# A change to a kernel

A Trainium2 kernel in raw Bass. Each change is traced through the code before it is run; then its result is given, and at the end why.

## The inputs

From the reference program:

~~~python
kernel_name = 'mk_flamingo_gated_d4_seqx_r8_f1e2d4'
~~~

The reference program's inputs, by name, type and shape:

~~~text
x: float32 [8, 128, 256]
ctx_2048: float32 [8, 128, 256]
mask_BxS2_ff1: float32 [8, 128]
g_xattn: float32 [4]
g_ffn: float32 [4]
L0_xattn_wq: float32 [256, 256]
L0_xattn_bq: float32 [256]
L0_xattn_wkv: float32 [512, 256]
L0_xattn_bkv: float32 [512]
L0_xattn_wp: float32 [256, 256]
L0_xattn_bp: float32 [256]
L0_ffn_W_router: float32 [256, 8]
L0_ffn_W_gate: float32 [256, 688]
L0_ffn_W_up: float32 [256, 688]
L0_ffn_W_down: float32 [688, 256]
L0_ffn_sA_gate: float32 [256, 8]
L0_ffn_sB_gate: float32 [8, 688]
L0_ffn_sA_up: float32 [256, 8]
L0_ffn_sB_up: float32 [8, 688]
L0_ffn_sA_down: float32 [688, 8]
L0_ffn_sB_down: float32 [8, 256]
L0_ffn_A_gate: float32 [8, 256, 8]
L0_ffn_B_gate: float32 [8, 8, 688]
L0_ffn_A_up: float32 [8, 256, 8]
L0_ffn_B_up: float32 [8, 8, 688]
L0_ffn_A_down: float32 [8, 688, 8]
L0_ffn_B_down: float32 [8, 8, 256]
L0_ffn_expert_bias: float32 [8]
L1_xattn_Wq: float32 [256, 256]
L1_xattn_bq: float32 [256]
L1_xattn_Wkv: float32 [256, 512]
L1_xattn_bkv: float32 [512]
L1_xattn_Wp: float32 [256, 256]
L1_xattn_bp: float32 [256]
L1_ffn_w1: float32 [704, 256]
L1_ffn_w2: float32 [704, 256]
L1_ffn_w3: float32 [256, 704]
L2_ffn_gate_w: float32 [16, 256]
L2_ffn_w_gate: float32 [16, 256, 176]
L2_ffn_w_up: float32 [16, 256, 176]
L2_ffn_w_down: float32 [16, 176, 256]
L2_ffn_ws_gate: float32 [256, 352]
L2_ffn_ws_up: float32 [256, 352]
L2_ffn_ws_down: float32 [352, 256]
L3_xattn_Wq: float32 [256, 256]
L3_xattn_bq: float32 [256]
L3_xattn_Wk: float32 [256, 256]
L3_xattn_bk: float32 [256]
L3_xattn_Wv: float32 [256, 256]
L3_xattn_bv: float32 [256]
L3_xattn_Wqf: float32 [64, 16]
L3_xattn_Wkf: float32 [64, 16]
L3_xattn_Wo: float32 [256, 256]
L3_xattn_bo: float32 [256]
L3_ffn_weight: float32 [256, 256]
L3_ffn_scale: float32 [256]
L3_ffn_expert_masks: float32 [32, 256, 256]
L3_ffn_router_w: float32 [32, 256]
~~~

## The kernel

This version passes the check below. Parts that the changes do not touch are left out, as marked.

~~~python
from contextlib import ExitStack
import concourse.bass as bass
from concourse import mybir
ALU = mybir.AluOpType
ACT = mybir.ActivationFunctionType
AX = mybir.AxisListType
F32 = mybir.dt.float32
BF16 = mybir.dt.bfloat16
FP16 = mybir.dt.float16
I32 = mybir.dt.int32
P = 128
NB = 8
S = 128
D = 256
DC = D // P
T = NB * S
# ... lines 17 to 22 stand in the diff
Q_MIN = 1e-8
E0, R0, F0 = 8, 8, 688
# ... lines 25 to 28 left out
E2, I2, CAP, IS2 = 16, 176, 128, 352
IH = I2 // 2
SLOTS = E2 * CAP
FD = 64
E3 = 32
# ... lines 34 to 38 left out
class Ring:
    def __init__(self, banks, full, evacuated):
        self.banks, self.full, self.evacuated = banks, full, evacuated
        self.filled = self.taken = 0
    def claim(self, pe, ahead=0):
        n = self.filled + ahead
        if n >= len(self.banks):
            pe.wait_ge(self.evacuated, n - len(self.banks) + 1)
        return self.banks[n % len(self.banks)]
    def fill(self, last_matmul):
        last_matmul.then_inc(self.full, 1)
        self.filled += 1
        return self.filled
    def take(self, eng):
        eng.wait_ge(self.full, self.taken + 1)
        self.taken += 1
        return self.banks[(self.taken - 1) % len(self.banks)]
    def release(self, last_read):
        last_read.then_inc(self.evacuated, 1)
        return self.taken
# ... lines 59 to 70 left out
        self.ap, self.at = ap, 0
    def tile(self, shape, dt=F32):
        n = 1
        for d in shape:
            n *= d
        size = (n * (4 if dt in (F32, I32) else 2) + 3) // 4
        v = self.ap[:, self.at:self.at + size]
        self.at += size
        assert self.at <= self.ap.shape[1], (self.at, self.ap.shape)
        if dt != F32:
            v = v.bitcast(dt)
        if len(shape) > 1:
            names = [f"d{i}" for i in range(len(shape))]
            v = v.rearrange(f"p ({' '.join(names)}) -> p {' '.join(names)}",
                            **{k: d for k, d in zip(names[1:], shape[1:])})
        return v
def bc(ap, shape):
    return ap.to_broadcast(shape)
def build(nc, A, out):
    ctx = ExitStack()
    with ctx:
        sems = {}
        def sig(name):
            if name not in sems:
                sems[name] = ctx.enter_context(nc.semaphore(name))
            return sems[name]
        def sb(name, shape, dt=F32):
            return ctx.enter_context(nc.sbuf_tensor(name, [P] + shape, dt))[...]
# ... lines 99 to 104 stand in the diff
        X = sb("X", [NB, D])
        xn = sb("xn", [NB, D])
# ... lines 107 to 113 stand in the diff
        identf = sb("identf", [P])
# ... lines 115 to 119 left out
        mask8 = sb("mask8", [8])
# ... lines 121 to 128 left out
        gates_raw = sb("gates_raw", [8])
# ... lines 130 to 134 left out
        q8 = sb("q8", [3, NB])
        am = sb("am", [P])
        qs = sb("qs", [P])
        qr = sb("qr", [P])
# ... lines 139 to 145 left out
        wfn = sb("wfn", [2, P])
# ... lines 147 to 156 left out
        w_q0, w_kv0, w_p0 = a.tile([DC, D]), a.tile([2 * DC, D]), a.tile([DC, D])
        wqT, wkT, wvT, wpT = [a.tile([DC, D]) for _ in range(4)]
        bq0, bk0 = a.tile([DC]), a.tile([DC])
        a.at = 6144
# ... lines 161 to 172 stand in the diff
        lt12 = a.tile([6 * D])
        sqk, invk = a.tile([NB, D]), a.tile([NB, D])
        a = Arena(weights)
        W1q, W1kv, W1p = a.tile([DC, D]), a.tile([DC, 2 * D]), a.tile([DC, D])
# ... lines 177 to 179 left out
        bv2, sv = a.tile([DC]), a.tile([DC])
# ... lines 181 to 183 left out
        a.at = 6208
        KT_odd = a.tile([NB, H // 2, P], BF16)
        k_stacks += [a.tile([H, 4, HD], BF16) for _ in range(3)]
        a.at = 10304
# ... lines 188 to 191 left out
        a.at = 12288
        QT, PE1 = a.tile([NB, H // 2, P], BF16), a.tile([2, T])
        a.at = 18928
        KT = [a.tile([NB, H // 2, P], BF16), KT_odd]
        a.at = 18928
# ... lines 197 to 211 left out
        a.at = 8576
# ... lines 213 to 216 left out
        a.at = 8576
# ... lines 218 to 224 left out
        gw, gwT = a.tile([D]), a.tile([DC, E2])
# ... lines 226 to 229 left out
        key_mask = a.tile([NB])
        rw, rwT = a.tile([D]), a.tile([DC, E3])
        w3n3, scale_row = a.tile([DC, D]), a.tile([D])
# ... lines 233 to 252 left out
        def norm_dve(dve, l, add, between=lambda t: None):
            for t in range(NB + 2):
                if t < NB:
                    done = add(t)
# ... lines 257 to 278 left out
        def keep_clock(pe, unread, times):
            columns = unread.shape[1]
            n = P if columns % P == 0 else columns // 2
            for _ in range(times):
                pe.matmul(unread.rearrange("p (a n) -> p a n", n=n), identh, bc(identh[:, 0:n].unsqueeze(1), [P, columns // n, n]),
                          start=True, stop=True)
        def tokens_T_pe(pe, src, ready, value, waits=(0, 0, 0, 0)):
# ... lines 286 to 288 left out
        def half_T_pe(pe, src, ready, value, g, waits=(0, 0, 0, 0)):
            for c in range(DC):
                bank = ring_a.claim(pe)
                for k in range(4):
                    if c == 0 and waits[k]:
                        keep_clock(pe, ring_a.claim(pe, 1), waits[k])
                    pe.wait_ge(ready, value(4 * g + k))
                    mm = pe.transpose(bank[:, k * P:(k + 1) * P],
                                      src[:, 4 * g + k, c * P:(c + 1) * P], identf)
                ids["xT", g] = ring_a.fill(mm)
# ... lines 299 to 312 left out
        def half_T_act(act, dst, g):
            for c in range(DC):
                bank = ring_a.take(act)
                ring_a.release(act.activation(dst[:, c, g * HALF:(g + 1) * HALF], bank, ACT.Copy))
        def tokens_T_act(act, dst, scale=None):
# ... lines 318 to 335 left out
        def qdq_dve(dve, step, tiles, scratch, ready, wait_tile):
            n = len(tiles)
            large, size, inv = (q8[:, i, 0:n] for i in range(3))
            for i, v in enumerate(tiles):
                wait_tile(i)
                step(dve.tensor_reduce(large[:, i:i + 1], v, AX.X, ALU.max, apply_absolute_value=True))
            step.wait()
            step(dve.tensor_scalar(size, large, 1.0 / 127.0, Q_MIN, ALU.mult, ALU.max))
            step.wait()
            step(dve.reciprocal(inv, size))
            step.wait()
            first = step.n
            for i, v in enumerate(tiles):
                step(dve.tensor_scalar(scratch[i], v, inv[:, i:i + 1], MAGIC, ALU.mult, ALU.add))
            for i, v in enumerate(tiles):
                step.wait(first + i + 1)
                dve.tensor_scalar(v, scratch[i], MAGIC, size[:, i:i + 1], ALU.subtract, ALU.mult).then_inc(ready, 1)
# ... lines 353 to 424 left out
        def down_pe(pe, w, cuts, lora=None, waits=0):
            for t in range(NB):
                if t == NB - 1:
                    keep_clock(pe, ring_a.claim(pe), waits)
# ... lines 429 to 449 left out
        def consts_pool(pool):
# ... lines 451 to 453 left out
            step(pool.affine_select(out=identf, in_=identf, compare_op=ALU.not_equal, fill=1.0, base=0,
                                    pattern=[[-1, P]], channel_multiplier=1))
# ... lines 456 to 462 stand in the diff
                step(pool.affine_select(out=v, in_=v, compare_op=ALU.not_equal, fill=1.0, base=0,
# ... lines 464 to 478 left out
            step(pool.iota(slot0, pattern=[[CAP, E2]], base=0, channel_multiplier=0,
                           allow_small_or_imprecise_dtypes=True))
            step(pool.iota(trash, pattern=[[2 * P, NB]], base=SLOTS, channel_multiplier=2,
# ... lines 482 to 488 stand in the diff
            for i in range(2):
# ... lines 490 to 496 stand in the diff
                half_T_pe(pe, cx, sig(f"cx{g}_loaded"), lambda t: 16, g)
# ... lines 498 to 502 left out
            def heads(w, x):
                for o in range(DC):
                    for g in range(2):
                        bank = ring_a.claim(pe)
                        for c in range(DC):
                            mm = pe.matmul(bank, w[:, c, o * P:(o + 1) * P], x[:, c, g * HALF:(g + 1) * HALF],
                                           start=(c == 0), stop=(c == DC - 1))
                        n = ring_a.fill(mm)
                return n
            ids["kT0"] = heads(wkT, cT)
            pe.wait_ge(sig("consts"), N_CONSTS)
            pe.wait_ge(sig("biases_split"), 1)
            for t in range(NB):
                bank = ring_a.claim(pe)
# ... lines 517 to 561 stand in the diff
            pe.wait_ge(ring_a.evacuated, ids["xT", 1])
            pe.wait_ge(sig("biases_split"), 2)
            project_pe(pe, wpT, "L0_xattn_bp")
        def xa0_act(act):
# ... lines 566 to 619 stand in the diff
            qdq_dve(dve, step, [xn[:, t, :] for t in range(NB)], [tmp[:, t, :] for t in range(NB)], sig("xq_ready"),
# ... lines 621 to 623 left out
            def scale_out(b, large0):
                size, inv = (q8[:, i, b:b + 1] for i in (1, 2))
                step.wait(large0)
                step(dve.tensor_scalar(size, q8[:, 0, b:b + 1], 1.0 / 127.0, Q_MIN, ALU.mult, ALU.max))
                step.wait()
                step(dve.reciprocal(inv, size))
                step.wait()
            def round_out(b):
                step(dve.tensor_scalar(tmp[:, b, :], xn[:, b, :], q8[:, 2, b:b + 1], MAGIC, ALU.mult, ALU.add))
# ... lines 633 to 666 stand in the diff
            norm_dve(dve, 1, add_to_x(dve, 0))
        CUTS0 = chunks(F0)
        def ff0_pe(pe):
# ... lines 670 to 674 left out
            pe.wait_ge(ring_a.evacuated, ids["xT", 1])
# ... lines 676 to 709 left out
            pe.wait_ge(ring_v.evacuated, z)
# ... lines 711 to 717 stand in the diff
            ring_a.release(act.activation(small[:, 0:NB * E0], bank[:, 0:NB * E0], ACT.Sigmoid))
# ... lines 719 to 725 left out
        def ff0_dve(dve, step):
# ... lines 727 to 750 left out
            dve.tensor_copy(w72[:, :, 1:, :], bc(sel.unsqueeze(3), [P, NB, E0, R0])).then_inc(sig("w72_ready"), 1)
# ... lines 752 to 835 left out
        inv = qr[:, 0:H]
# ... lines 837 to 1023 left out
            def step(j, c0):
                m, c = trails(j, c0, LAG_TURN)
                if m is not None and by_tensor(c):
                    wait_turn_pe(act, j, c)
                    act.activation(pt1(c, 1).rearrange("p s k q -> p (s k q)"), turn_bank, ACT.Copy).then_inc(sig("y1_copied"), 1)
                m, c = trails(j, c0, LAG_SPREAD)
                if m is not None and c % H == H - 1:
                    t = row_tile(j, c)
                    wait_step(act, "sums1_spread", t)
                    wait_step(act, "o1_read", t + -1)
                    act.activation(scale1.rearrange("p c q -> p (c q)"), psum[:, TURN_BANK, 0:DC * P], ACT.Copy)                       .then_inc(sig("scale1_ready"), 1)
                n, c = trails(j, c0, 0)
                if n is None:
                    return
                if isinstance(j, int) and c == LATE_AT["repeat"]:
                    repeat(LATE_PAIR)
                wait_step(act, "m1_ready", n)
                wait_step(act, "y1_ready", n + -3)
                act.activation(pe1(c), psum[:, score_banks(c), :].rearrange("p a b -> p (a b)"), ACT.Exp,
                               scale=-1.0, bias=am[:, bass.ds(n, 1)], accum_out=qs[:, bass.ds(n, 1)]).then_inc(sig("p1_ready"), 1)
# ... lines 1044 to 1457 left out
        def xa2_act(act):
# ... lines 1459 to 1479 left out
            for p in range(2 * STEPS2):
# ... lines 1481 to 1484 left out
                at = pair_banks(p)
# ... lines 1486 to 1494 left out
        def xa2_dve(dve, step):
# ... lines 1496 to 1503 left out
            def add(b):
# ... lines 1505 to 1511 left out
                dve.tensor_tensor(X[:, b, :], X[:, b, :], share, ALU.add).then_inc(sig("x2_added"), 1)
# ... lines 1513 to 1519 left out
        probs2, left2, hot2a, hot2b, scr2, place2 = (rout2(i) for i in range(6))
        col2 = [small[:, 6 * N2 + i * NB:6 * N2 + (i + 1) * NB] for i in range(16)]
        sel2 = route2[:, 0:N2 // 2].bitcast(BF16).rearrange("p (t e) -> p t e", e=E2)
        slots = [[route2[:, N2 // 2 + (2 * k + i) * NB:N2 // 2 + (2 * k + i + 1) * NB].bitcast(I32) for i in range(2)]
# ... lines 1524 to 1530 stand in the diff
            ring_a.fill(mm)
# ... lines 1532 to 1538 stand in the diff
            for t in range(NB):
                for u in range(t + 1):
                    mm = pe.matmul(bank[:, t * E2:(t + 1) * E2], tri if u == t else onesb, sel2[:, u, :],
# ... lines 1542 to 1578 left out
        def ff2_act(act):
            bank = ring_a.take(act)
# ... lines 1581 to 1587 stand in the diff
                if e >= 2:
                    act.wait_ge(ring_v.evacuated, ids["expert", 1, e - 2])
                ring_a.release(act.activation(sge[0:IH, e % 2, :, :].rearrange("p a b -> p (a b)"), bank[0:IH, 0:2 * P], ACT.Silu))
            for e in range(E2 + 2):
                if e < E2:
                    bank = ring_a.take(act)
                    if e >= 2:
                        act.wait_ge(ring_v.full, ids["expert", 1, e - 2])
# ... lines 1596 to 1604 left out
        def ff2_dve(dve, step):
# ... lines 1606 to 1608 left out
            shape = [P, NB, E2]
# ... lines 1610 to 1616 stand in the diff
            step.wait()
            step(dve.tensor_tensor(probs2, probs2, bc(m.unsqueeze(2), shape), ALU.mult))
# ... lines 1619 to 1675 left out
        def ff2_pool(pool):
            consts3_pool(pool)
            pool.wait_ge(sig("moe_in_zeroed"), 32)
            for k in range(2):
                pool.wait_ge(sig("routed"), 3 * (k + 1))
                for t in range(NB):
                    pool.indirect_dma_start(moe_in[:, :], bass.IndirectOffsetOnAxis(ap=slots[k][0][:, t:t + 1], axis=0),
                                            xn[:, t, :], None).then_inc(sig("scattered"), 16)
            for i in range(4):
                pool.wait_ge(sig(f"eo{i}_stored"), 16 * (E2 // 4))
# ... lines 1686 to 1694 left out
        def loads_ff2(sp):
            sp.wait_ge(sig("zeros_ready"), 1)
            zeros = xT.rearrange("p c (a n) -> p (c a) n", n=D)
            for i in range(2):
# ... lines 1699 to 1705 stand in the diff
            load(sp, Wsd[:, 0:full, :], A["L2_ffn_ws_down"][0:full * P, :].rearrange("(c p) n -> p c n", p=P), "shared_loaded")
            load(sp, Wsd[0:IS2 - full * P, full, :], A["L2_ffn_ws_down"][full * P:IS2, :], "shared_loaded")
            loads3(sp)
        def ff2_sp(sp):
# ... lines 1710 to 1717 left out
            for i in range(E2 // 4):
                if i == 3:
                    sp.wait_ge(ring_v.full, ids["shared_done"])
                load(sp, bnat[i], moe_in[i * 4 * P:(i + 1) * 4 * P, :].rearrange("(e p) n -> p e n", p=P),
                     f"bnat{i}_loaded")
            for e in range(E2):
# ... lines 1724 to 1729 stand in the diff
        def turn_masks_sp(sp, ep):
            sp.wait_ge(sig("wm_ready"), 2 * ep + 2)
            pair = WT[:, 2 * ep:2 * ep + 2, :, :].rearrange("p e c (o q) -> p (e c o) q", q=P)
            sp.dma_start_transpose(pair, wm[:, ep % WM_PAIRS, :, :, :, :].rearrange("p c k o n -> p (c k o n)"))\
# ... lines 1734 to 1743 stand in the diff
            ring_v.fill(mm)
            pe.wait_ge(ring_a.evacuated, n)
            def heads(i, x, at):
                for o in range(DC):
                    for g in range(2):
                        bank = ring_a.claim(pe)
                        for c in range(DC):
                            mm = pe.matmul(bank, w3T4[:, i, c, o * P:(o + 1) * P], x[:, c, g * HALF:(g + 1) * HALF],
                                           start=(c == 0), stop=(c == DC - 1))
                        ids[at] = ring_a.fill(mm)
# ... lines 1754 to 1761 left out
            def keys(b):
                banks = [ring_a.claim(pe, i) for i in range(2)]
# ... lines 1764 to 1819 left out
        def xa3_act(act):
# ... lines 1821 to 1827 stand in the diff
                for o in range(DC):
                    for g in range(2):
# ... lines 1830 to 1836 stand in the diff
                ring_a.release(act.activation(vaug[:, t, :, 0:HD], bank[:, 0:D].rearrange("p (h d) -> p h d", h=H), ACT.Identity,
                                              scale=key_mask[:, t:t + 1]))
            for b in range(NB):
# ... lines 1840 to 1843 left out
                if b >= 2:
                    act.wait_ge(ring_v.full, ids["kv", b - 2])
# ... lines 1846 to 1855 left out
        def masks_pool(pool, e0, e1):
            pool.wait_ge(sig("wq3_ready"), 1)
            for e in range(e0, e1):
# ... lines 1859 to 1862 left out
                pool.tensor_tensor(wm[:, ep % WM_PAIRS, :, k, :, :],
                                   mk[:, e % 6, :, :].rearrange("p o (c n) -> p c o n", c=DC),
                                   w3n3.rearrange("p o (c n) -> p c o n", c=DC), ALU.mult).then_inc(sig("wm_ready"), 1)
        def xa3_pool(pool):
            masks_pool(pool, 4, E3)
# ... lines 1868 to 1874 stand in the diff
            dve.wait_ge(sig("wq3_ready"), 1)
# ... lines 1876 to 1885 left out
        def xa3_dve(dve, step):
            for t in range(NB):
                bank = ring_v.take(dve)
                o = bank[:, 0:H * HA].rearrange("p (h d) -> p h d", h=H)
                den, inv = am[:, t * H:(t + 1) * H], qr[:, t * H:(t + 1) * H]
# ... lines 1891 to 1894 left out
                ring_v.release(dve.tensor_tensor(xn[:, t, :].rearrange("p (h d) -> p h d", h=H), o[:, :, 0:HD],
# ... lines 1896 to 1912 stand in the diff
                    sp.wait_ge(sig("wm_ready"), e - 5)
# ... lines 1914 to 1921 left out
        WALK = NB + EP3 - 1
        N_WALK = WALK + 1
        probs3 = small[:, 0:N3].rearrange("p (t e) -> p t e", e=E3)
        scr3 = small[:, N3:2 * N3].rearrange("p (t e) -> p t e", e=E3)
# ... lines 1926 to 1944 left out
        over_tiles, finished = a.tile([NB, EP3], BF16), a.tile([NB], I32)
# ... lines 1946 to 1952 stand in the diff
            ring_a.fill(mm)
            mm = tokens_logits_pe(pe, 7, rwT, E3, 3)
# ... lines 1955 to 1968 left out
            for g in range(2):
                for i, x in enumerate(xnat):
                    banks = [ring_a.claim(pe)]
                    if ring_a.filled + 1 >= len(ring_a.banks):
                        pe.wait_ge(ring_a.evacuated, ring_a.filled + 2 - len(ring_a.banks))
# ... lines 1974 to 1998 left out
        def ff3_act(act):
            bank = ring_a.take(act)
# ... lines 2001 to 2007 stand in the diff
                        bank = ring_a.take(act)
                        at = (i * DC + c) * T + g * HALF
# ... lines 2010 to 2012 left out
            for i in range(NB):
                done = act.value_load(finished[0:1, i:i + 1], min_val=1, max_val=ring_v.taken + WALK)
                act.wait_ge(ring_v.evacuated, done)
                act.activation(acc3[:, i, :], acc3[:, i, :], ACT.Identity, scale=meta_sorted[:, i, 1:2]).then_inc(sig("weighted"), 1)
        def ff3_dve(dve, step):
            shape = [P, NB, E3]
            split = sig("x_split")
            for g in range(2):
# ... lines 2021 to 2024 left out
                dve.scalar_tensor_tensor(rest, x, X_SCALE, first, ALU.mult, ALU.subtract).then_inc(split, 1)
# ... lines 2026 to 2037 left out
            dve.tensor_tensor(hot3, bc(code3.unsqueeze(2), shape), order, ALU.is_equal).then_inc(sig("hot_ready"), 1)
            by_expert3 = [P, E3, NB]
            step(dve.tensor_tensor(above3, bc(code3.unsqueeze(1), by_expert3), bc(desc.unsqueeze(2), by_expert3), ALU.is_gt))
# ... lines 2041 to 2047 stand in the diff
            step.wait()
# ... lines 2049 to 2076 left out
            dve.tensor_scalar(pair_of_i, pair_of, 1.0, float(DC * 2 * D), ALU.subtract, ALU.mult).then_inc(sig("walk_ready"), 1)
# ... lines 2078 to 2102 left out
            step(dve.tensor_reduce(members[:, 1, :], here_odd, AX.X, ALU.add))
            step.wait()
# ... lines 2105 to 2111 stand in the diff
                if j % 8 == 0:
                    dve.load(regs, tile_of_i[0:1, j:j + 8])
                at = dve.snap(regs[j % 8], min_val=0, max_val=(NB - 1) * P)
# ... lines 2115 to 2124 left out
        def consts3_pool(pool):
            done = sig("consts3")
# ... lines 2127 to 2129 left out
            pool.iota(places, pattern=[[P, NB]], base=0, channel_multiplier=1, **exact).then_inc(done, 1)
            pool.wait_ge(done, 1)
            pool.tensor_copy(meta.bitcast(I32)[:, :, 0], places).then_inc(done, 1)
            pool.iota(tiles3, pattern=[[1, NB]], base=0, channel_multiplier=0, **exact).then_inc(done, 1)
            pool.iota(pairs3, pattern=[[1, EP3]], base=0, channel_multiplier=0, **exact).then_inc(done, 1)
            pool.iota(steps3, pattern=[[1, N_WALK]], base=1, channel_multiplier=0, **exact).then_inc(done, 1)
        def count_pool(pool):
            pool.wait_ge(ring_v.full, ids["kv", NB - 1])
            pool.iota(count_to, pattern=[[1, T]], base=0, channel_multiplier=0,
                      allow_small_or_imprecise_dtypes=True).then_inc(sig("consts3"), 1)
        def ff3_pool(pool):
            pool.wait_ge(sig("meta_ready"), 2)
            for t in range(NB):
# ... lines 2143 to 2149 stand in the diff
                pool.tensor_tensor(acc3[:, i, :], acc3[:, i, :], scale_row, ALU.mult).then_inc(sig("y_ready"), 1)
# ... lines 2151 to 2153 left out
        def load(eng, dst, src, name):
            eng.dma_start(dst, src).then_inc(sig(name), 16)
        def load_column(eng, dst, src, name):
            eng.dma_start(dst, src, allow_slow_non_contiguous=True).then_inc(sig(name), 16)
        def loads0(sp):
# ... lines 2159 to 2162 left out
            for i, src in enumerate((A["L0_xattn_bkv"][D:2 * D], A["L1_xattn_bkv"][0:D])):
                load(sp, bias_left[:, i * D:(i + 1) * D], src.partition_broadcast(3), "first_biases_loaded")
# ... lines 2165 to 2180 stand in the diff
            load(sp, Wd[:, 0:full, :], A["L0_ffn_W_down"][0:full * P, :].rearrange("(c p) n -> p c n", p=P), "ff0_loaded")
            load(sp, Wd[0:F0 - full * P, full, :], A["L0_ffn_W_down"][full * P:F0, :], "ff0_loaded")
# ... lines 2183 to 2250 left out
~~~

## The check

Each version is built for the chip and then run in the instruction-level simulator with its race detector on. The run must end, and the outputs must be finite and agree with the reference within bounds. A version can fail by a data race, a semaphore race, a deadlock, NaN or inf, wrong values, a read of memory that it has not written, or a refusal by the build. The simulator fills memory that was never written with NaN and refuses most reads of bytes that still belong to an earlier tile.

## Change 1, to the kernel above

~~~diff
--- before.py
+++ after.py
@@ -17,6 +17,8 @@
 H = 16
 HD = D // H
 HA = HD + 1
+WIDE = 32
+PAD_V = WIDE - HA
 HALF = T // 2
 MAGIC = 1.5 * 2.0 ** 23
 LN_EPS = 1e-5
@@ -99,6 +101,7 @@
         psum = ctx.enter_context(nc.psum_tensor("psum", [P, 8, 512], F32))[...]
         ring_a = Ring([psum[:, i, :] for i in range(4)], sig("act_bank_full"), sig("act_bank_evacuated"))
         ring_v = Ring([psum[:, i, :] for i in range(4, 8)], sig("dve_bank_full"), sig("dve_bank_evacuated"))
+        ring_t = Ring([psum[:, i, :] for i in (2, 3)], sig("turned0_full"), sig("turned0_copied"))
         ring_p = Ring([psum[:, i, :] for i in (4, 5, 0, 1, 2, 3)], sig("token_bank_full"), sig("token_bank_evacuated"))
         ids = {}
         x_done = {}
@@ -107,7 +110,8 @@
         xT = sb("xT", [DC, T])
         cx = sb("cx", [NB, D])
         cT = sb("cT", [DC, T])
-        vaug = sb("vaug", [NB, H, HA])
+        vaug_flat = sb("vaug", [NB * H * HA + PAD_V])
+        vaug = vaug_flat[:, 0:NB * H * HA].rearrange("p (t h d) -> p t h d", h=H, d=HA)
         hT = sb("hT", [6, T])
         tmp = hT[:, 4:6, :].rearrange("p a (b d) -> p (a b) d", d=D)
         sg = sb("sg", [2, HALF])
@@ -161,12 +165,16 @@
         Wr, ebias = a.tile([DC, E0]), a.tile([E0])
         a = Arena(arena)
         qT0, kT0 = a.tile([DC, T]), a.tile([DC, T])
-        kBD0 = a.tile([2, DC, H // DC, S])
+        kBD0 = a.tile([2, DC, 4, S])
+        mask4 = a.tile([4])
+        a.at += 8 * DC * S - 4
         SH = a.tile([4, 4, S])
         PT0 = a.tile([4, 4 * S])
         Wg, Wu, Wd = a.tile([DC, F0]), a.tile([DC, F0]), a.tile([6, D])
         Ag, Au, Ad = a.tile([DC, LR]), a.tile([DC, LR]), a.tile([6, LR])
         Bg, Bu, Bd = a.tile([F0]), a.tile([F0]), a.tile([D])
+        a.at = 20976
+        OT0 = a.tile([2, 4 * S])
         a = Arena(arena)
         w72, w72T = a.tile([NB, E0 + 1, R0]), a.tile([T])
         zg, zu, zd = a.tile([T]), a.tile([T]), a.tile([T])
@@ -456,7 +464,7 @@
             pool.memset(xT, 0.0).then_inc(sig("zeros_ready"), 1)
             for v, x in ((identb, 0.0), (identh, 0.0), (onesf, 1.0), (onesb, 1.0), (tri, 1.0), (mask8, 1.0),
                          (pairm, 0.0), (neg_half, -0.5), (m1024, -1024.0),
-                         (vaug[:, :, :, HD:HA], 1.0)):
+                         (vaug[:, :, :, HD:HA], 1.0), (vaug_flat[:, NB * H * HA:], 0.0)):
                 step(pool.memset(v, x))
             step.wait()
             for v in (identb, identh):
@@ -482,7 +490,7 @@
                            allow_small_or_imprecise_dtypes=True))
             step.wait()
         N_IDENTITY = 2
-        N_CONSTS = 11 + 3 + 2 + 6
+        N_CONSTS = 11 + 4 + 2 + 6
         def consts_dve(dve, step):
             dve.wait_ge(sig("consts"), N_CONSTS)
             step(dve.tensor_copy(blk16, bc(mask8.unsqueeze(2), [P, 8, 16])))
@@ -490,7 +498,9 @@
                 step(dve.tensor_reduce(par[:, i:i + 1], mask8[:, i::2], AX.X, ALU.add))
             step.wait()
         STEPS0 = NB * 4
-        LAG_T0, LAG_V0 = 2, 3
+        LAG_T0, LAG_V0, LAG_C0, LAG_O0 = 2, 3, 4, 5
+        def out0(b):
+            return psum[:, b % 2, :]
         def xa0_pe(pe):
             pe.wait_ge(sig("consts"), N_IDENTITY)
             for g in range(2):
@@ -517,45 +527,58 @@
                 for c in range(DC):
                     pe.matmul(bank[:, 0:D], cT[:, c, t * P:(t + 1) * P], wvT[:, c, :], start=(c == 0), stop=False)
                 ring_a.fill(add_bias_pe(pe, bank, "L0_xattn_bv"))
-            pe.wait_ge(sig("wq_ready"), DC)
+            pe.wait_ge(sig("w0_ready"), DC)
             weight_T_pe(pe, w_q0)
-            pe.wait_ge(sig("wp_ready"), DC)
+            pe.wait_ge(sig("w0_ready"), 2 * DC)
             weight_T_pe(pe, w_p0)
-            pe.wait_ge(sig("wkv1_loaded"), 16)
+            pe.wait_ge(sig("kv1_loaded"), 32)
             keys1_pe(pe, 0, 6)
             n = tokens_T_pe(pe, xn, sig("xq_ready"), lambda t: t + 1)
             pe.wait_ge(ring_a.evacuated, n)
             n = heads(wqT, xT)
             pe.wait_ge(ring_a.evacuated, n)
-            for n in range(STEPS0 + LAG_V0):
-                if n < STEPS0:
+            for n in range(STEPS0 + LAG_O0):
+                if n < STEPS0 and n % 2 == 0:
                     b, i = divmod(n, 4)
                     pe.wait_ge(sig("kbd_ready"), 2 * b + i // 2 + 1)
-                    bank = ring_v.claim(pe)
-                    ids["s0", n] = ring_v.fill(pe.matmul(
-                        bank, qT0[:, i // 2, b * S:(b + 1) * S],
-                        kBD0[:, b % 2, i // 2, 4 * (i % 2):4 * (i % 2) + 4, :].rearrange("p h k -> p (h k)"), start=True, stop=True))
+                    if n >= LAG_V0:
+                        pe.wait_ge(sig("p0_ready"), n - LAG_V0 + 1)
+                    banks = ring_v.claim(pe), ring_v.claim(pe, 1)
+                    for k in range(2):
+                        ids["s0", n + k] = ring_v.fill(pe.matmul(
+                            banks[k], qT0[64 * k:64 * k + 64, i // 2, b * S:(b + 1) * S],
+                            kBD0[64 * k:64 * k + 64, b % 2, i // 2, :, :].rearrange("p h k -> p (h k)"), start=True, stop=True))
+                b, i = divmod(n - LAG_O0, 4)
+                if b >= 0 and i == 3:
+                    pe.wait_ge(sig("out0_copied"), b + 1)
+                    for j in range(4):
+                        mm = pe.transpose(out0(b)[:, j * P:(j + 1) * P], OT0[:, b % 2, j * S:(j + 1) * S], identf)
+                    mm.then_inc(sig("out0_turned"), 1)
                 m = n - LAG_T0
                 if 0 <= m < STEPS0:
-                    bank = ring_a.claim(pe)
+                    bank = ring_t.claim(pe)
                     keep_clock(pe, bank, {0: 2}.get(m, 0))
                     pe.wait_ge(sig("p0_ready"), m + 1)
                     for j in range(4):
                         mm = pe.transpose(bank[:, j * S:(j + 1) * S], SH[:, m % 4, j, :], identf)
-                    ids["t0", m] = ring_a.fill(mm)
+                    ids["t0", m] = ring_t.fill(mm)
                 m = n - LAG_V0
-                if m >= 0:
+                if 0 <= m < STEPS0:
                     b, i = divmod(m, 4)
-                    if m == STEPS0 - 2:
+                    if i == 0 and b >= 2:
+                        pe.wait_ge(sig("out0_read"), b - 1)
+                    keep_clock(pe, out0(b), {0: 4}.get(m, 0))
+                    pe.wait_ge(ring_t.evacuated, ids["t0", m])
+                    for j in range(4):
+                        at = (b * H + 4 * i + j) * HA
+                        mm = pe.matmul(out0(b)[WIDE * j:WIDE * (j + 1), i * S:(i + 1) * S], vaug_flat[:, at:at + WIDE],
+                                       PT0[:, m % 4, j * S:(j + 1) * S], start=True, stop=True)
+                    mm.then_inc(sig("v0_done"), 1)
+                    if m == STEPS0 - 1:
+                        pe.wait_ge(sig("out0_read"), NB - 1)
+                        half_T_pe(pe, xn, sig("oq_ready"), lambda t: t + 1, 0)
                         keys1_pe(pe, 6, 7)
-                    bank = ring_v.claim(pe)
-                    keep_clock(pe, bank, {0: 4, STEPS0 - 3: 3}.get(m, 0))
-                    pe.wait_ge(ring_a.evacuated, ids["t0", m])
-                    for j in range(4):
-                        mm = pe.matmul(bank[:, j * HA:(j + 1) * HA], PT0[:, m % 4, j * S:(j + 1) * S], vaug[:, b, 4 * i + j, :],
-                                       start=True, stop=True)
-                    ids["v0", m] = ring_v.fill(mm)
-            half_T_pe(pe, xn, sig("oq_ready"), lambda t: t + 1, 0)
+            pe.wait_ge(sig("out0_read"), NB)
             keys1_pe(pe, 7, NB)
             half_T_pe(pe, xn, sig("oq_ready"), lambda t: t + 1, 1)
             keep_clock(pe, ring_a.claim(pe), 2)
@@ -566,54 +589,67 @@
             tokens_T_act(act, cT)
             for dst in (wkT, wvT):
                 weight_T_act(act, dst)
-            act.wait_ge(sig("b0_loaded"), 32)
-            def heads(dst, bias):
+            act.wait_ge(sig("small0_loaded"), 64)
+            def heads(dst, bias, scale=1.0):
                 for o in range(DC):
                     for g in range(2):
                         bank = ring_a.take(act)
-                        ring_a.release(act.activation(dst[:, o, g * HALF:(g + 1) * HALF], bank, ACT.Identity, bias=bias[:, o:o + 1]))
+                        ring_a.release(act.activation(dst[:, o, g * HALF:(g + 1) * HALF], bank, ACT.Identity, bias=bias[:, o:o + 1],
+                                                      scale=scale))
             heads(kT0, bk0)
             act.wait_ge(sig("consts"), N_CONSTS)
             for t in range(NB):
                 bank = ring_a.take(act)
                 ring_a.release(act.activation(vaug[:, t, :, 0:HD], bank[:, 0:D].rearrange("p (h d) -> p h d", h=H), ACT.Copy))
-            act.wait_ge(sig("gates_loaded"), 32)
+            act.wait_ge(sig("small0_loaded"), 64)
             act.activation(gates, gates_raw, ACT.Tanh).then_inc(sig("gates_ready"), 1)
             for dst in (wqT, wpT):
                 weight_T_act(act, dst)
             keys1_act(act, 0, 6)
             act.wait_ge(sig("moe_in_zeroed"), 32)
             tokens_T_act(act, xT)
-            heads(qT0, bq0)
-            for n in range(STEPS0 + LAG_T0):
+            act.wait_ge(sig("bq0_scaled"), 1)
+            heads(qT0, bq0, HD ** -0.5)
+            for n in range(STEPS0 + LAG_C0):
+                b, i = divmod(n - LAG_C0, 4)
+                if b >= 0 and i == 3:
+                    act.wait_ge(sig("v0_done"), 4 * b + 4)
+                    if b >= 2:
+                        act.wait_ge(sig("out0_turned"), b - 1)
+                    act.activation(OT0[:, b % 2, :], out0(b), ACT.Copy).then_inc(sig("out0_copied"), 1)
+                m = n - LAG_T0
+                if 0 <= m < STEPS0:
+                    if m >= 4:
+                        act.wait_ge(sig("v0_done"), m - 3)
+                    bank = ring_t.take(act)
+                    ring_t.release(act.activation(PT0[:, m % 4, :], bank, ACT.Copy))
                 if n < STEPS0:
                     act.wait_ge(ring_v.evacuated, ids["s0", n])
                     p = SH[:, n % 4, :, :]
-                    act.activation(p, p, ACT.Exp, scale=HD ** -0.5).then_inc(sig("p0_ready"), 1)
-                m = n - LAG_T0
-                if m >= 0:
-                    if m >= 4:
-                        act.wait_ge(ring_v.full, ids["v0", m - 4])
-                    bank = ring_a.take(act)
-                    ring_a.release(act.activation(PT0[:, m % 4, :], bank, ACT.Copy))
+                    act.activation(p[:, 3, :], ring_v.banks[(ids["s0", n] - 1) % 4][:, 3 * S:], ACT.Exp, bias=am[:, 4 * n + 3:4 * n + 4])
+                    act.activation(p[:, 0:3, :], p[:, 0:3, :], ACT.Exp).then_inc(sig("p0_ready"), 1)
+            half_T_act(act, xT, 0)
             keys1_act(act, 6, 7)
-            half_T_act(act, xT, 0)
             keys1_act(act, 7, NB)
             half_T_act(act, xT, 1)
         def xa0_pool(pool):
+            pool.wait_ge(sig("small0_loaded"), 64)
+            pool.tensor_scalar(bq0, bq0, HD ** -0.5, None, ALU.mult).then_inc(sig("bq0_scaled"), 1)
             pool.wait_ge(ring_a.evacuated, ids["kT0"])
             pool.wait_ge(sig("xq_ready"), NB)
+            pool.tensor_tensor(mask4, mask8[:, 0:4], mask8[:, 4:8], ALU.add).then_inc(sig("mask4_ready"), 1)
+            pool.wait_ge(sig("mask4_ready"), 1)
             for b in range(NB):
                 for c in range(DC):
                     if b >= 2:
                         pool.wait_ge(ring_v.full, ids["s0", 4 * (b - 2) + 3])
-                    pool.tensor_tensor(kBD0[:, b % 2, c, :, :], bc(kT0[:, c, b * S:(b + 1) * S].unsqueeze(1), [P, 8, S]),
-                                       bc(mask8.unsqueeze(2), [P, 8, S]), ALU.mult).then_inc(sig("kbd_ready"), 1)
+                    pool.tensor_tensor(kBD0[:, b % 2, c, :, :], bc(kT0[:, c, b * S:(b + 1) * S].unsqueeze(1), [P, 4, S]),
+                                       bc(mask4.unsqueeze(2), [P, 4, S]), ALU.mult).then_inc(sig("kbd_ready"), 1)
         def xa0_dve(dve, step):
             biases_dve(dve, step, 0, FIRST_BIASES)
             dve.wait_ge(sig("w0_loaded"), 16 * 2)
-            for w, ready in ((w_q0, "wq_ready"), (w_p0, "wp_ready")):
-                qdq_dve(dve, step, [w[:, o, :] for o in range(DC)], [tmp[:, o, :] for o in range(DC)], sig(ready),
+            for w in (w_q0, w_p0):
+                qdq_dve(dve, step, [w[:, o, :] for o in range(DC)], [tmp[:, o, :] for o in range(DC)], sig("w0_ready"),
                         lambda i: None)
             dve.wait_ge(sig("x_loaded"), 16)
             norm_dve(dve, 0, lambda t: (sig("x_loaded"), 16))
@@ -633,34 +669,32 @@
                 step.wait()
                 dve.tensor_scalar(xn[:, b, :], tmp[:, b, :], MAGIC, q8[:, 1, b:b + 1], ALU.subtract, ALU.mult)\
                    .then_inc(sig("oq_ready"), 1)
-            for n in range(STEPS0 + LAG_V0):
+            for n in range(STEPS0 + LAG_O0):
                 if n < STEPS0:
+                    dve.wait_ge(ring_v.full, ids["s0", n | 1])
                     bank = ring_v.take(dve)
                     s = bank.rearrange("p (j k) -> p j k", j=4)
                     mx = am[:, 4 * n:4 * n + 4]
-                    step(dve.tensor_reduce(mx, s, AX.X, ALU.max))
+                    step(dve.tensor_reduce(mx, s, AX.X, ALU.max, negate=True))
                     step.wait()
                     if n >= 4:
-                        dve.wait_ge(ring_a.full, ids["t0", n - 4])
-                    ring_v.release(dve.tensor_tensor(SH[:, n % 4, :, :], s, bc(mx.unsqueeze(2), [P, 4, S]), ALU.subtract))
-                m = n - LAG_V0
-                if m >= 0:
-                    b, i = divmod(m, 4)
-                    bank = ring_v.take(dve)
-                    o = bank[:, 0:4 * HA].rearrange("p (h d) -> p h d", h=4)
-                    inv = qr[:, 4 * m:4 * m + 4]
+                        dve.wait_ge(ring_t.full, ids["t0", n - 4])
+                    ring_v.release(dve.tensor_tensor(SH[:, n % 4, 0:3, :], s[:, 0:3, :], bc(mx[:, 0:3].unsqueeze(2), [P, 3, S]), ALU.add))
+                b, i = divmod(n - LAG_O0, 4)
+                if b >= 0 and i == 3:
+                    dve.wait_ge(sig("out0_turned"), b + 1)
+                    o = out0(b).rearrange("p (h d) -> p h d", d=WIDE)
+                    inv = qr[:, H * b:H * (b + 1)]
                     step(dve.reciprocal(inv, o[:, :, HD]))
                     step.wait()
-                    done = ring_v.release(dve.tensor_tensor(
-                        xn[:, b, 4 * HD * i:4 * HD * (i + 1)].rearrange("p (h d) -> p h d", h=4), o[:, :, 0:HD],
-                        bc(inv.unsqueeze(2), [P, 4, HD]), ALU.mult))
-                    if i == 3:
-                        dve.wait_ge(ring_v.evacuated, done)
-                        large0 = step(dve.tensor_reduce(q8[:, 0, b:b + 1], xn[:, b, :], AX.X, ALU.max, apply_absolute_value=True))
-                    elif i == 0 and b >= 1:
-                        scale_out(b - 1, large0)
-                    elif i == 1 and b >= 1:
-                        round_out(b - 1)
+                    dve.tensor_tensor(xn[:, b, :].rearrange("p (h d) -> p h d", h=H), o[:, :, 0:HD],
+                                      bc(inv.unsqueeze(2), [P, H, HD]), ALU.mult).then_inc(sig("out0_read"), 1)
+                    dve.wait_ge(sig("out0_read"), b + 1)
+                    large0 = step(dve.tensor_reduce(q8[:, 0, b:b + 1], xn[:, b, :], AX.X, ALU.max, apply_absolute_value=True))
+                elif b >= 1 and i == 0:
+                    scale_out(b - 1, large0)
+                elif b >= 1 and i == 1:
+                    round_out(b - 1)
             scale_out(NB - 1, large0)
             round_out(NB - 1)
             dve.wait_ge(sig("gates_ready"), 1)
@@ -711,7 +745,7 @@
             down_pe(pe, Wd, CUTS0, (zd, Bd))
         def ff0_act(act):
             half_T_act(act, xT, 0)
-            act.wait_ge(sig("bv1_loaded"), 16)
+            act.wait_ge(sig("kv1_loaded"), 32)
             values1_act(act, 0)
             half_T_act(act, xT, 1)
             bank = ring_a.take(act)
@@ -1524,7 +1558,7 @@
                  for k in range(2)]
         wsel = [route2[:, N2 // 2 + (4 + k) * NB:N2 // 2 + (5 + k) * NB] for k in range(2)]
         def ff2_pe(pe):
-            pe.wait_ge(sig("gw_loaded"), 16)
+            pe.wait_ge(sig("shared_loaded"), 16 * 5)
             bank = ring_a.claim(pe)
             for c in range(DC):
                 mm = pe.transpose(bank[:, c * E2:(c + 1) * E2], gw[0:E2, c * P:(c + 1) * P], identf[0:E2, 0:E2])
@@ -1532,7 +1566,7 @@
             mm = tokens_logits_pe(pe, 5, gwT, E2, 0, (0, 6, 2, 4), 1)
             ids["logits2"] = ring_v.fill(mm)
             pe.wait_ge(sig("o2_read"), NB)
-            pe.wait_ge(sig("shared_loaded"), 16 * 4)
+            pe.wait_ge(sig("shared_loaded"), 16 * 5)
             hidden_pe(pe, Wsg, Wsu, CUTS2, end=1)
             pe.wait_ge(sig("sel_ready"), 1)
             bank = ring_v.claim(pe)
@@ -1581,7 +1615,7 @@
             ring_a.release(act.activation(gwT.rearrange("p c e -> p (c e)"), bank[:, 0:DC * E2], ACT.Copy))
             tokens_T_act(act, xT)
             act.wait_ge(ring_v.evacuated, ids["logits2"])
-            act.activation(probs2, probs2, ACT.Exp).then_inc(sig("exp2_ready"), 1)
+            act.activation(probs2, probs2, ACT.Exp).then_inc(sig("route_exp_ready"), 1)
             hidden_act(act, CUTS2, ACT.Silu, ids["up", 5])
             def gated(e):
                 bank = ring_a.take(act)
@@ -1610,7 +1644,7 @@
             step(dve.tensor_reduce(m, lg, AX.X, ALU.max))
             step.wait()
             ring_v.release(dve.tensor_tensor(probs2, lg, bc(m.unsqueeze(2), shape), ALU.subtract))
-            dve.wait_ge(sig("exp2_ready"), 1)
+            dve.wait_ge(sig("route_exp_ready"), 1)
             step(dve.tensor_reduce(md, probs2, AX.X, ALU.add))
             step.wait()
             step(dve.reciprocal(m, md))
@@ -1699,7 +1733,7 @@
                 load(sp, moe_in[i * T:(i + 1) * T, :].rearrange("(a p) n -> p a n", p=P), zeros, "moe_in_zeroed")
         def loads_ff2_weights(sp):
             sp.wait_ge(*x_done[NB - 1, 3])
-            load(sp, gw[0:E2, :], A["L2_ffn_gate_w"], "gw_loaded")
+            load(sp, gw[0:E2, :], A["L2_ffn_gate_w"], "shared_loaded")
             load(sp, Wsg, A["L2_ffn_ws_gate"].rearrange("(c p) n -> p c n", p=P), "shared_loaded")
             load(sp, Wsu, A["L2_ffn_ws_up"].rearrange("(c p) n -> p c n", p=P), "shared_loaded")
             full = IS2 // P
@@ -1724,6 +1758,7 @@
                 sp.wait_ge(ring_a.evacuated, ids["expert_out", e])
                 load(sp, moe_out[e * P:(e + 1) * P, :], eo[:, e % 4, :], f"eo{e % 4}_stored")
         PAIRS3 = E3 // 2
+        L3_LOADS = 1 + 4 + 2 * (H // DC) + 2 + 3
         WM_PAIRS = 4
         def wm_turned(ep):
             return sig(f"wm{ep % WM_PAIRS}_turned"), 16 * (ep // WM_PAIRS + 1)
@@ -1734,10 +1769,10 @@
               .then_inc(wm_turned(ep)[0], 16)
         ROWS64 = [0, 2, 1, 3, 4, 6, 5, 7]
         def xa3_pe(pe):
-            pe.wait_ge(sig("xa3_loaded"), 16 * 4)
+            pe.wait_ge(sig("l3_loaded"), 16 * L3_LOADS)
             for w in (w3q, w3k, w3v, w3o):
                 n = weight_T_pe(pe, w)
-            pe.wait_ge(sig("wf_loaded"), 32 * H // DC)
+            pe.wait_ge(sig("l3_loaded"), 16 * L3_LOADS)
             bank = ring_v.claim(pe)
             for i in range(2):
                 mm = pe.transpose(bank[:, i * FD:(i + 1) * FD], wfn[0:FD, i, :], identf[0:FD, 0:FD])
@@ -1821,7 +1856,7 @@
             act.wait_ge(ring_v.full, ids["shared_done"])
             for i in range(4):
                 weight_T_act(act, w3T4[:, i, :, :])
-            act.wait_ge(sig("b3_loaded"), 32)
+            act.wait_ge(sig("l3_loaded"), 16 * L3_LOADS)
             for i in range(4):
                 act.wait_ge(sig(f"eo{i}_stored"), 16 * (E2 // 4))
             def heads(dst, bias):
@@ -1830,7 +1865,7 @@
                         bank = ring_a.take(act)
                         ring_a.release(act.activation(dst[:, o, g * HALF:(g + 1) * HALF], bank, ACT.Identity, bias=bias[:, o:o + 1]))
             heads(kT3, bk2)
-            act.wait_ge(sig("key_mask_loaded"), 16)
+            act.wait_ge(sig("l3_loaded"), 16 * L3_LOADS)
             act.activation(vaug[:, :, :, HD], bc(key_mask.unsqueeze(2), [P, NB, H]), ACT.Copy).then_inc(sig("mask_ready"), 1)
             for t in range(NB):
                 bank = ring_a.take(act)
@@ -1868,7 +1903,7 @@
             count_pool(pool)
         def keys3_dve(dve, step):
             low = sg[:, 0, :].rearrange("p (c n) -> p c n", c=DC)
-            dve.wait_ge(sig("w3n_loaded"), 16)
+            dve.wait_ge(sig("l3_loaded"), 16 * L3_LOADS)
             step(dve.tensor_scalar(low, w3n3, -0.25, None, ALU.is_lt))
             step.wait()
             dve.scalar_tensor_tensor(w3n3, w3n3, 0.25, low, ALU.is_gt, ALU.subtract).then_inc(sig("wq3_ready"), 1)
@@ -1896,17 +1931,17 @@
                                                  bc(inv.unsqueeze(2), [P, H, HD]), ALU.mult))
             norm_dve(dve, 7, add_to_x(dve, 6))
         def loads3(sp):
-            load(sp, w3n3, A["L3_ffn_weight"].rearrange("(c p) n -> p c n", p=P), "w3n_loaded")
+            load(sp, w3n3, A["L3_ffn_weight"].rearrange("(c p) n -> p c n", p=P), "l3_loaded")
             for dst, name in ((w3q, "Wq"), (w3k, "Wk"), (w3v, "Wv"), (w3o, "Wo")):
-                load(sp, dst, A["L3_xattn_" + name].rearrange("(c p) n -> p c n", p=P), "xa3_loaded")
+                load(sp, dst, A["L3_xattn_" + name].rearrange("(c p) n -> p c n", p=P), "l3_loaded")
             for i, name in enumerate(("Wqf", "Wkf")):
                 for h in range(H // DC):
-                    load(sp, wfn[0:FD, i, h * HD:(h + 1) * HD], A["L3_xattn_" + name], "wf_loaded")
+                    load(sp, wfn[0:FD, i, h * HD:(h + 1) * HD], A["L3_xattn_" + name], "l3_loaded")
             for dst, name in ((bq2, "bq"), (bk2, "bk")):
-                load_column(sp, dst, A["L3_xattn_" + name].rearrange("(c p) -> p c", p=P), "b3_loaded")
-            load_column(sp, key_mask, A["mask_BxS2_ff1"].rearrange("b n -> n b"), "key_mask_loaded")
-            load(sp, rw[0:E3, :], A["L3_ffn_router_w"], "rw_loaded")
-            load(sp, scale_row, A["L3_ffn_scale"].partition_broadcast(P), "scale_loaded")
+                load_column(sp, dst, A["L3_xattn_" + name].rearrange("(c p) -> p c", p=P), "l3_loaded")
+            load_column(sp, key_mask, A["mask_BxS2_ff1"].rearrange("b n -> n b"), "l3_loaded")
+            load(sp, rw[0:E3, :], A["L3_ffn_router_w"], "l3_loaded")
+            load(sp, scale_row, A["L3_ffn_scale"].partition_broadcast(P), "l3_loaded")
         def load_masks(sp):
             for e in range(E3):
                 if e >= 6:
@@ -1946,7 +1981,7 @@
         meta_rows = nc.dram_tensor("meta_rows", (T, 2), F32)
         out_rows = out.rearrange("b s d -> (b s) d")
         def ff3_pe(pe):
-            pe.wait_ge(sig("rw_loaded"), 16)
+            pe.wait_ge(sig("l3_loaded"), 16 * L3_LOADS)
             bank = ring_a.claim(pe)
             for c in range(DC):
                 mm = pe.transpose(bank[:, c * E3:(c + 1) * E3], rw[0:E3, c * P:(c + 1) * P], identf[0:E3, 0:E3])
@@ -2001,7 +2036,7 @@
             ring_a.release(act.activation(rwT.rearrange("p c e -> p (c e)"), bank[:, 0:DC * E3], ACT.Copy))
             tokens_T_act(act, xT)
             act.wait_ge(ring_v.evacuated, ids["logits3"])
-            act.activation(scr3, probs3, ACT.Exp).then_inc(sig("exp3_ready"), 1)
+            act.activation(scr3, probs3, ACT.Exp).then_inc(sig("route_exp_ready"), 1)
             for g in range(2):
                 for i in range(2):
                     for c in range(DC):
@@ -2041,7 +2076,7 @@
             step.wait()
             with nc.allow_low_precision(reason="whole numbers up to 8"):
                 dve.tensor_reduce(counts3, above3, AX.X, ALU.add).then_inc(sig("counts_ready"), 1)
-            dve.wait_ge(sig("exp3_ready"), 1)
+            dve.wait_ge(sig("route_exp_ready"), 2)
             step(dve.tensor_reduce(total3, scr3, AX.X, ALU.add))
             step.wait()
             step(dve.reciprocal(weight3, total3))
@@ -2105,7 +2140,7 @@
             step(dve.tensor_reduce(members[:, 0, :], here, AX.X, ALU.add))
             step.wait()
             dve.wait_ge(sig("acc3_zeroed"), 1)
-            dve.wait_ge(sig("scale_loaded"), 16)
+            dve.wait_ge(sig("l3_loaded"), 16 * L3_LOADS)
             dve.wait_ge(sig("walk_ready"), 2)
             regs = [dve.alloc_register(f"sum_at{j}") for j in range(8)]
             for j in range(WALK):
@@ -2143,7 +2178,7 @@
                 pool.indirect_dma_start(meta_rows[:, :], bass.IndirectOffsetOnAxis(ap=slot_rows3[:, t:t + 1], axis=0),
                                         meta[:, t, :], None).then_inc(sig("meta_scattered"), 16)
             pool.wait_ge(sig("meta_loaded"), 16)
-            pool.wait_ge(sig("scale_loaded"), 16)
+            pool.wait_ge(sig("l3_loaded"), 16 * L3_LOADS)
             pool.wait_ge(sig("stored"), 16 * NB)
             for i in range(NB):
                 pool.wait_ge(sig("weighted"), i + 1)
@@ -2165,16 +2200,16 @@
             load(sp, X, A["x"].rearrange("b s d -> s b d"), "x_loaded")
             for dst, name in ((w_q0, "L0_xattn_wq"), (w_p0, "L0_xattn_wp")):
                 load(sp, dst, A[name].rearrange("(c p) n -> p c n", p=P), "w0_loaded")
-            load(sp, gates_raw[:, 0:4], A["g_xattn"].partition_broadcast(P), "gates_loaded")
-            load(sp, gates_raw[:, 4:8], A["g_ffn"].partition_broadcast(P), "gates_loaded")
+            load(sp, gates_raw[:, 0:4], A["g_xattn"].partition_broadcast(P), "small0_loaded")
+            load(sp, gates_raw[:, 4:8], A["g_ffn"].partition_broadcast(P), "small0_loaded")
             for dst, src in ((bq0, A["L0_xattn_bq"]), (bk0, A["L0_xattn_bkv"][0:D])):
-                load_column(sp, dst, src.rearrange("(c p) -> p c", p=P), "b0_loaded")
+                load_column(sp, dst, src.rearrange("(c p) -> p c", p=P), "small0_loaded")
             for i, name in list(enumerate(BIASES))[FIRST_BIASES:]:
                 load(sp, bias_left[:, i * D:(i + 1) * D], A[name].partition_broadcast(3), "biases_loaded")
             loads_ff2(sp)
             sp.wait_ge(ring_a.full, ids["wkv0_turned"])
-            load(sp, W1kv, A["L1_xattn_Wkv"].rearrange("(c p) n -> p c n", p=P), "wkv1_loaded")
-            load_column(sp, bv2, A["L1_xattn_bkv"][D:2 * D].rearrange("(c p) -> p c", p=P), "bv1_loaded")
+            load(sp, W1kv, A["L1_xattn_Wkv"].rearrange("(c p) n -> p c n", p=P), "kv1_loaded")
+            load_column(sp, bv2, A["L1_xattn_bkv"][D:2 * D].rearrange("(c p) -> p c", p=P), "kv1_loaded")
             full = F0 // P
             for dst, name in ((Wg, "L0_ffn_W_gate"), (Wu, "L0_ffn_W_up")):
                 load(sp, dst, A[name].rearrange("(c p) n -> p c n", p=P), "ff0_loaded")
~~~

### Trace

1. Hunks in order.
- Constants: WIDE = 32, PAD_V = 15.
- `ring_t` over PSUM banks 2 and 3, with two new semaphores.
- `vaug` becomes a view of `vaug_flat`, 2176 + 15 floats.
- Arena: `kBD0` is halved, `mask4` and a skip follow it, and `OT0` sits at 20976.
- `consts_pool`: one more memset; N_CONSTS + 1.
- `xa0_pe`: paired K=64 scores, V output transposed into banks 0 and 1, transposes on `ring_t`, moved `half_T_pe` and `keys1_pe`.
- `xa0_act`, `xa0_pool`, `xa0_dve`: counterparts, with `bq0` scaled, part of the shift done in Exp, and `OT0` copies.
- Merged semaphores: `w0_ready`, `small0_loaded`, `kv1_loaded`, `shared_loaded`, `l3_loaded`, `route_exp_ready`.

2. Arena layout. `kBD0` is 2·2·4·128 = 2048 floats, `mask4` 4, the skip 8·2·128 − 4 = 2044; the sum is 4096, as before, so SH and later tiles do not move. qT0 to PT0 end at 12288. Wg, Wu, Wd end at 16576; with LR = 72 the remaining tiles end at 18928, below `OT0` (20976 to 22000). What `keys1_act` writes, and where, is in omitted lines. A [NB, D] fp32 buffer at 18928 would end exactly at 20976, but the print does not settle this.

3. V padding. The last slice starts at 127·17 = 2159 and ends at 2191 = 2176 + 15. Could it read NaN? `(vaug_flat[:, NB * H * HA:], 0.0)` fills the tail, PE waits for `consts` at N_CONSTS, and the memset list grew by one, as the constant did. Columns 17 to 31 of other slices are the next head's values, all evacuated by ACT before the loop. They are finite and land in unused rows.

4. Scores. `mask4` adds the two halves of mask8, so on partitions 64k to 64k+63 its column h selects head 4k+h of that chunk. For n = 2 (i = 2, chunk 1), k = 0 and 1 give steps 2 and 3. Operands start at partition 0 or 64. The Trainium skill's PSUM page says different row tiles may not write one bank together; the pair uses consecutive `ring_v` banks, so they differ.

5. Score-bank reuse. ACT now reads `[:, 3 * S:]` after DVE has released the bank. Can PE overwrite it? At n = 4, PE reuses the banks of steps 0 and 1 and waits p0_ready ≥ 2; at n = 30 it reuses 26 and 27 and waits ≥ 28. At n = 2 two banks are still unused by this loop. ACT and DVE do not meet in the bank either, since ACT waits on `ring_v.evacuated`. `am` reaches column 127, and its negated maximum is waited for and then ordered by that same release.

6. SH and PT0. DVE waits `ring_t.full` for t0(n − 4) before writing SH, and ACT writes slot 3 only after DVE's release. ACT's second Exp carries p0_ready, and the skill calls ScalarE's queue strict FIFO. PT0 for m waits v0_done ≥ m − 3, which is V of step m − 4.

7. `ring_t` shares banks with `ring_a` and its first claims wait for nothing. The context line `pe.wait_ge(ring_a.evacuated, n)` after the q heads drains all of `ring_a` first, which also frees banks 0 and 1 for `keep_clock` and V.

8. Output layout. Head 4i+j gives rows 32j to 32j+31, columns i·128 onward. All 128 rows are written, so ACT's full copy reads no unwritten byte. Transposing block i puts head 4i+j at column 128i + 32j, which is h = 4i+j in `"p (h d)"` with d = 32. Column 16 is the denominator. Each V matmul is a complete start/stop group, so clearing bits in its quadrant destroys no partial sum.

9. `out0` handshakes. Batch 0: V ends at PE n = 6, ACT copies at its n = 7, PE transposes at n = 8, DVE reads at n = 8. Batch 2 enters bank 0 at PE n = 11 after out0_read ≥ 1. `OT0` for batch 2 waits out0_turned ≥ 1. Cycle test: DVE at n = 8 needs scores 8 and 9, issued by PE earlier in n = 8; those need p0_ready ≥ 6, which is ACT n = 5. ACT n = 7 needs s0(6), made at PE n = 6. No back-edge appears. Last: V(31) at PE n = 34, ACT copy at 35, PE transposes at 36; the ranges end at 36 and 35, so all run.

10. Does the early `half_T_pe` at n = 34 hit bank 1, where batch 7 is live? `ring_a` fills before the loop: cx 4, wk/wv 2, k heads 4, values 8, wq/wp 2, keys 6, tokens 4, q heads 4; total 34, so the next is bank 2. This takes one bank per weight and per key tile, which the omitted bodies do not show; two per weight also leaves remainder 2. `half_T_pe` then takes banks 2 and 3, and `keys1_pe(6,7)` bank 0. Banks 2 and 3 are drained by the wait for t0(31), bank 0 by out0_read ≥ 7. Bank 1 falls to `keys1_pe(7, NB)`, which follows out0_read ≥ 8. ACT consumes half 0, key 6, key 7, half 1, in PE's order.

11. DVE output. For each batch, `out0_read` is waited at b + 1 before the maximum reads xn. `scale_out(b − 1)` comes at i = 0 and `round_out` at i = 1; batch 7 follows the loop. The multiply has one PSUM input. `qr` uses 16·8 = 128 columns.

12. Scaling. Pool waits small0_loaded 64, scales `bq0`, and ACT waits `bq0_scaled`; scale·in + scaled bias equals 0.25(q + b). `mask4` has its own wait between two Pool instructions, and the closing `step.wait()` of the constants precedes it.

13. Merged counts. small0: 4 loads, 64. kv1: 2, 32. shared: 5, 80. L3_LOADS = 1 + 4 + 16 + 2 + 3 = 26, matching 1, 4, 16, 2, key mask, rw, scale. All printed waits on these take the full total, so no partial mix can meet one. `w0_ready` partial waits count one engine's ordered increments. The second `route_exp_ready` increment follows logits3, long after DVE passed value 1. The SP loads joined in each total have no printed wait between them that depends on a consumer.

14. Weighing. The riskiest access is the early reuse of `ring_a` banks at n = 34 beside live bank 1; the fill count 34 and `pe.wait_ge(sig("out0_read"), NB - 1)` close it under the stated count. `OT0` placement and the allocator's treatment of 60 extra bytes remain unseen. No printed line leads to a failure, so a pass is expected.

Verdict before the run: it passes the check (chance of passing: 78 in 100).

### Result

The version passed the check. It also gave the right result on a Trainium2 chip.

## Why change 1 passed

A near version deadlocked:

~~~text
DeadlockException: Deadlock detected!
simulate(): machine quiescent with 6 timeline(s) still parked — deadlock:
  The program has branches, so an instruction said to be still to come may never run.
  Core 0: PL is stuck at I-10077 (TensorScalarPtr, kernel.py:634): b0_loaded (Sem235) is 0 and must be >= 32. Nothing found on this core adds to it.
  Core 0: ACT is stuck at I-8407 (EventSemaphore, just before kernel.py:594): bq0_scaled (Sem226) is 0 and must be >= 1. PL I-10077 (TensorScalarPtr, kernel.py:634) would add 1, but PL is stuck at it.
[cut]
~~~

From that version to this one:

~~~diff
--- before.py
+++ after.py
@@ -168,4 +168,5 @@
         kBD0 = a.tile([2, DC, 4, S])
         mask4 = a.tile([4])
+        a.at += 8 * DC * S - 4
         SH = a.tile([4, 4, S])
         PT0 = a.tile([4, 4 * S])
@@ -575,6 +576,8 @@
                     mm.then_inc(sig("v0_done"), 1)
                     if m == STEPS0 - 1:
+                        pe.wait_ge(sig("out0_read"), NB - 1)
                         half_T_pe(pe, xn, sig("oq_ready"), lambda t: t + 1, 0)
                         keys1_pe(pe, 6, 7)
+            pe.wait_ge(sig("out0_read"), NB)
             keys1_pe(pe, 7, NB)
             half_T_pe(pe, xn, sig("oq_ready"), lambda t: t + 1, 1)
@@ -631,5 +634,5 @@
             half_T_act(act, xT, 1)
         def xa0_pool(pool):
-            pool.wait_ge(sig("b0_loaded"), 32)
+            pool.wait_ge(sig("small0_loaded"), 64)
             pool.tensor_scalar(bq0, bq0, HD ** -0.5, None, ALU.mult).then_inc(sig("bq0_scaled"), 1)
             pool.wait_ge(ring_a.evacuated, ids["kT0"])
~~~

The version holds because each consumer of the four `small0_loaded` loads waits on that name. The easiest place to break it is the renamed load semaphore. Both bias column loads and both gate loads now increment `small0_loaded`, 4 × 16 = 64. `xa0_pool` opens with `pool.wait_ge(sig("small0_loaded"), 64)` before it scales `bq0`.

The near version still had `pool.wait_ge(sig("b0_loaded"), 32)` there. Its message says `b0_loaded` is 0 and "Nothing found on this core adds to it". PL I-10077 therefore never runs, `bq0_scaled` stays 0, and ACT is stuck at I-8407 before the q heads. The rule comes from the code and the message: a wait on a semaphore that nothing increments never ends.

The near version also lacked `a.at += 8 * DC * S - 4` and the waits on `out0_read` for `NB - 1` and `NB`. Its message shows nothing about those, and neither omission was run alone. In the passing code the waits keep the reused `ring_a` banks 0 and 1 from being written before DVE has finished with `out0`: `NB - 1` covers batch 6 in bank 0, `NB` batch 7 in bank 1.

The trace in hindsight. The forecast was right. Step 12 closed the near version's fault ("Pool waits small0_loaded 64"), step 13 counted its loads, and step 10 gave the two `out0_read` waits their purpose.

Step 9 is false at "ACT n = 7 needs s0(6), made at PE n = 6": ACT at n = 7 waits for s0(7), issued with s0(6) at PE n = 6, and for t0(5) from PE n = 7. Neither makes a cycle.

Steps 2 (LR = 72) and 10 (34 fills) rest partly on left-out lines. Step 2 passes over the printed `KT` tile, 4096 words after `a.at = 18928`; its arena is not printed. The pass settles the doubts on `OT0` and space for this run.

To carry over. When loads are merged under a new semaphore name, search every engine's waits for the old names, newly added instructions included, and recount the total. When fixed PSUM banks are shared with a ring, check that the ring's next claims wait for the last reader of those banks.
